# Two-layer block: attention, then retention, each followed by expert mixtures

A Trainium2 kernel in raw Bass, and a series of changes to it. Each change is traced through the code, then its result is given.

The kernel handles one of eight sequences per turn, and in a turn with `prev` true the layer 1 experts of the sequence before run in the same `mixture` as the layer 0 experts of the current one. PE writes projections, scores, transposes and expert products into eight PSUM banks; ACT and DVE read those banks and compute softmax, norms, router choices and rotations, while SP, ACT and the GPSIMD queue move rows by DMA. Within a turn attention runs over eight query tiles, the expert mixture over groups of four row tiles, and retention over eight chunks. Semaphore counts order every hand-over between engines, `link` orders dependent DVE instructions, and counts such as that of `chain` begin again at each turn.

## The inputs

The reference program's inputs, by name, type and shape:

~~~text
L0_attn_X: float32 [8, 1024, 128]
L0_attn_W_Q: float32 [128, 128]
L0_attn_W_K: float32 [128, 128]
L0_attn_W_V: float32 [128, 128]
L0_ffn_router_w: float32 [128, 8]
L0_ffn_router_b: float32 [8]
L0_ffn_we_gate: float32 [8, 128, 128]
L0_ffn_we_up: float32 [8, 128, 128]
L0_ffn_we_down: float32 [8, 128, 128]
L1_attn_W_Q: float32 [128, 1024]
L1_attn_W_K: float32 [128, 1024]
L1_attn_W_V: float32 [128, 1024]
L1_attn_gn_weight: float32 [128]
L1_attn_gn_bias: float32 [128]
L1_ffn_Wg: float32 [128, 32]
L1_ffn_W1: float32 [32, 128, 64]
L1_ffn_W2: float32 [32, 64, 128]
L1_ffn_W3: float32 [32, 128, 64]
L1_ffn_Ws1: float32 [128, 128]
L1_ffn_Ws2: float32 [128, 128]
L1_ffn_Ws3: float32 [128, 128]
~~~

## The kernel

This version passes the check below. Parts that the changes do not touch are left out, as marked.

~~~python
import numpy as np
import concourse.bass as bass
from concourse import mybir
from contextlib import ExitStack
F32 = mybir.dt.float32
F32R = mybir.dt.float32r
BF16 = mybir.dt.bfloat16
U32 = mybir.dt.uint32
I32 = mybir.dt.int32
ALU = mybir.AluOpType
ACT = mybir.ActivationFunctionType
AX = mybir.AxisListType
P = 128
B, T, D = 8, 1024, 128
NT = T // P
HALF = NT // 2
BANK = 512
EPS = 1e-5
E0, F0, K0 = 8, 128, 2
E1, F1, K1 = 32, 64, 4
CAP = 4 * (B * T * K1) // E1
H = 8
GAMMA = 0.96875
ROPE = 64
GROUPS = 16
GW = D // GROUPS
GRP = 4
TILES0 = -(-((T * K0 + E0 * (P - 1)) // P) // GRP) * GRP
TILES1 = -(-((T * K1 + E1 * (P - 1)) // P) // GRP) * GRP
DROP = 65536.0
YK = 16
XE, YE = 3, 3
HB = BANK // D
def constants():
# ... lines 35 to 42 left out
    return {
# ... lines 44 to 51 left out
        "c_iota": np.tile(np.arange(E1, dtype=np.float32), (P, 1)),
    }
def two_layer_block(nc, a, out):
    ctx = ExitStack()
    with ctx:
        def sb(name, shape, dt=F32):
            return ctx.enter_context(nc.sbuf_tensor(name, shape, dt))
        signals = []
        def signal(name):
            signals.append(ctx.enter_context(nc.semaphore(name)))
            return signals[-1]
        class Chain:
            def __init__(self, signal, eng):
                self.sem, self.eng, self.n = signal, eng, 0
            def link(self, ins):
                self.n += 1
                ins.then_inc(self.sem, 1)
                self.eng.wait_ge(self.sem, self.n)
# ... lines 70 to 162 left out
        psum = ctx.enter_context(nc.psum_tensor("psum", [P, 8 * BANK], F32))
        bank = [psum[:, i * BANK:(i + 1) * BANK] for i in range(8)]
        s_w = [ctx.enter_context(nc.semaphore(f"s_w{i}")) for i in range(3)]
        x_first = ctx.enter_context(nc.semaphore("x_first"))
        s_const = ctx.enter_context(nc.semaphore("s_const"))
        turn_over = ctx.enter_context(nc.semaphore("turn_over"))
        turn_next = ctx.enter_context(nc.semaphore("turn_next"))
        counted = ctx.enter_context(nc.semaphore("counted"))
        e_sent = [ctx.enter_context(nc.semaphore(f"e_sent{i}")) for i in range(2)]
        e_back = [[ctx.enter_context(nc.semaphore(f"e_back{i}_{j}")) for j in range(NT)] for i in range(2)]
# ... lines 173 to 246 left out
        rows_in = [nc.dram_tensor(f"rows_in{i}", (n * P, D), F32, kind="Internal").ap() for i, n in enumerate(n_tiles)]
        rows_out = [nc.dram_tensor(f"rows_out{i}", (n * P, D), F32, kind="Internal").ap() for i, n in enumerate(n_tiles)]
        rows_zero = [ctx.enter_context(nc.semaphore(f"rows_zero{i}")) for i in range(2)]
# ... lines 250 to 253 left out
        W = [F0, F1]
        CHUNK = lambda i: NT - 1 - i
        def gate_up_ps(work, n):
            layer = work[n][0]
            f = W[layer]
            first = 1 + n % 2 if layer else (1, 6)[n % 2]
            ps = psum[:, first * BANK:(first + GRP * 2 * f // BANK) * BANK]
            return ps, ps.rearrange("p (t u f) -> p t u f", u=2, f=f)
        def end_turn(eng, b):
            eng.drain().then_inc(turn_over, 1)
            eng.wait_ge(turn_next, b + 1)
            eng.sem_inc(counted, 1)
        def turns(eng, turn):
            turn(0, 0, False, True)
            with eng.Fori(0, B // 2 - 1) as pair:
                turn(pair * 2 + 1, 1, True, True)
                turn(pair * 2 + 2, 0, True, True)
            turn(B - 1, 1, True, False)
        PAIRS = [(t, t + 1) for t in range(0, NT, 2)]
        SUM0, SILU0, END0 = (12, 13, 14, 15), (15, 17), (16, 18)
        STATS1, ROOT1, NORM1 = (17, 19), 22, 22
        SUM1, SILU1, END1 = ((1, 1), (2, 3), (3, 2), (4, 1)), (3, 4), ((4, 2), (5, 2))
        STATS0, NORM0 = (NT - 2, 3), (NT - 1, 2)
        block = ctx.enter_context(nc.Block())
        @block.sync
        def _(sp):
            broadcast = lambda v, n: v.rearrange("(o e) -> o e", o=1).to_broadcast([P, n])
            loads = [
                [(ident[:], a["c_ident"]),
                 (wr0[:], a["L0_ffn_router_w"]), (br0[:], broadcast(a["L0_ffn_router_b"], E0)),
                 (wqkv0[:, 0, :], a["L0_attn_W_Q"]), (wqkv0[:, 1, :], a["L0_attn_W_K"]), (wqkv0[:, 2, :], a["L0_attn_W_V"]),
# ... lines 285 to 300 left out
            for n, part_loads in enumerate(loads):
                for dst, src in part_loads:
                    sp.dma_start(dst, src).then_inc(s_w[n], 16)
                if n == 1:
                    sp.wait_ge(s_const, 6)
# ... lines 306 to 309 left out
            def expert_rows(work, sent):
                for n, (layer, g) in enumerate(work):
                    if g == 0:
                        sp.wait_ge(e_sent[layer], sent[layer])
                    if n >= XE:
                        sp.wait_ge(m_x, n - XE + 1)
                    sp.dma_start(xe[n % XE][:], rows_in[layer][g * GRP * P:(g + 1) * GRP * P, :]
                                 .rearrange("(t p) d -> p t d", p=P)).then_inc(e_in[n % XE], 16)
            def store(b, par):
                sp.wait_ge(y_ready, 2)
                sp.dma_start(y_store[:, bass.ds(b * NT, NT), :], z[par][:]).then_inc(y_out, 16)
                sp.wait_ge(y_out, 16)
            def turn(b, par, prev, more):
                expert_rows(groups_of(0, 1) if prev else groups_of(0),
                            [b * (16 * NT * K0) + 16 * NT * K0, b * (16 * NT * K1)])
                if more:
                    if prev:
                        sp.wait_ge(y_ready, 2)
                    sp.dma_start(x[1 - par][:], x_load[:, bass.ds(b * NT + NT, NT), :]).then_inc(x_in, 16)
                if prev:
                    store(b - 1, 1 - par)
                end_turn(sp, b)
# ... lines 332 to 335 left out
        def _(pool):
# ... lines 337 to 345 left out
            def answers_stored(n):
                for j in range(YE):
                    pool.wait_ge(e_out[j], 16 * len(range(j, n, YE)))
            def fetch(layer, par, t):
                at, ring = slots[layer * (1 + par)], YK // chosen[layer]
                if t >= ring:
                    pool.wait_ge(m_sum[layer], t - ring + 1)
                for k in range(chosen[layer]):
                    n = k * NT + t
                    nc.gpsimd.indirect_dma_start(yk[:, t % ring * chosen[layer] + k, :], None, rows_out[layer],
                                                 bass.IndirectOffsetOnAxis(ap=at[:, n:n + 1], axis=0)
                                                 ).then_inc(e_back[layer][t], 16)
            def turn(b, par, prev, more):
                pool.wait_ge(r_slot[0], 1)
                if not prev:
# ... lines 361 to 387 left out
        def _(act):
            def layernorm(n):
                act.wait_ge(ln_var[n], 1)
                nc.scalar.activation(std[:], mv[:, :, 1], ACT.Sqrt, bias=eps[:, 0:1]).then_inc(ln_std[n], 1)
            def transposed(layer):
                for h in range(2):
                    act.wait_ge(xT_ps[layer], h + 1)
                    nc.scalar.copy(xT[:, h * BANK:(h + 1) * BANK], bank[h]).then_inc(xT_sb[layer], 1)
            def router_exp(layer):
                act.wait_ge(r_le[layer], 1)
                lo = E1 if layer == 0 else 0
                hi = E1 + chosen[layer]
                nc.scalar.activation(ex[:, :, lo:hi], le[:, :, lo:hi], ACT.Exp).then_inc(r_ex[layer], 1)
            def mixture(work, between):
                for i in range(len(work) + 3):
                    if i < len(work):
                        act.wait_ge(m_x, i + 1)
                        if i >= 2:
                            act.wait_ge(m_gu, i - 1)
                        nc.scalar.copy(xeT[:, i % 2, :], bank[0]).then_inc(m_xT, 1)
                    if 1 <= i <= len(work):
                        k = i - 1
                        act.wait_ge(m_gu, k + 1)
                        if k >= 2:
                            act.wait_ge(m_hm, k - 1)
                        ps, f = gate_up_ps(work, k)[1], W[work[k][0]]
                        nc.scalar.activation(sg[:, k % 2, 0:GRP * f].rearrange("p (t f) -> p t f", f=f),
                                             ps[:, :, 0, :], ACT.Silu).then_inc(m_sg, 1)
                    if i >= 3:
                        k = i - 3
                        layer, g = work[k]
                        act.wait_ge(m_d, k + 1)
                        if k >= YE:
                            act.wait_ge(e_out[k % YE], 16 * (k // YE))
                        nc.scalar.copy(ye[k % YE][:].rearrange("p t d -> p (t d)"), bank[4 + k % 2]).then_inc(m_y, 1)
                        act.wait_ge(m_y, k + 1)
                        act.dma_start(rows_out[layer][g * GRP * P:(g + 1) * GRP * P, :].rearrange("(t p) d -> p t d", p=P),
                                      ye[k % YE][:]).then_inc(e_out[k % YE], 16)
                    between(i)
            def mixture_silu(layer, h):
                act.wait_ge(m_sum[layer], (h + 1) * HALF)
                half = acc[:, h * HALF:(h + 1) * HALF, :]
                nc.scalar.activation(half, half, ACT.Silu).then_inc(m_g[layer], 1)
# ... lines 431 to 440 left out
            def group_norm():
                act.wait_ge(g_var, 1)
                nc.scalar.activation(gstd[:], gvar[:], ACT.Sqrt, bias=eps[:, 0:1]).then_inc(g_std, 1)
# ... lines 444 to 452 left out
            def chunk_hi(i):
                if i >= 2:
                    act.wait_ge(t_proj, 6 * (i - 1))
                c = CHUNK(i)
                nc.scalar.copy(x_hi[:, i % 2, :], xT[:, c * P:(c + 1) * P]).then_inc(t_hi, 1)
            def take_half(i, j):
                act.wait_ge(t_proj, 6 * i + j + 1)
                if i:
                    act.wait_ge(t_t, 4 * (i - 1) + (1, 3, 2, 4)[j])
                    act.wait_ge(t_q, i)
                nc.scalar.copy(rp[:, j // 2, (j % 2) * BANK:(j % 2 + 1) * BANK], bank[j % 2]).then_inc(t_raw, 1)
            def silu_q(i):
                act.wait_ge(t_rope, 4 * i + 2)
                if i >= 2:
                    act.wait_ge(t_g, 2 * (i - 1))
                nc.scalar.activation(rQ[i % 2][:], rp[:, 0, :], ACT.Silu).then_inc(t_q, 1)
            act.wait_ge(s_const, 6)
            layernorm(2)
            def turn(b, par, prev, more):
                transposed(0)
                for j in range(4):
                    act.wait_ge(a_proj, j + 1)
                    dst, h = (qT, kT)[j // 2], j % 2
                    nc.scalar.activation(dst[:, h * BANK:(h + 1) * BANK], bank[2 + j], ACT.Copy,
                                         scale=float(D) ** -0.5 if j < 2 else 1.0).then_inc(a_qk, 1)
                if prev:
                    group_norm()
# ... lines 480 to 517 left out
                silu_q(0)
                for i in range(NT):
                    if i + 2 < NT:
                        chunk_hi(i + 2)
                    for j in range(4):
                        act.wait_ge(t_t, 4 * i + j + 1)
                        dst, h = (rQT, rKT)[j % 2], j // 2
                        nc.scalar.activation(dst[:, h * BANK:(h + 1) * BANK], bank[2 + j % 2], ACT.Silu).then_inc(t_tT, 1)
                        if j == 1 and i + 1 < NT:
                            take_half(i + 1, 0)
                    if i + 1 < NT:
                        for j in range(1, 4):
                            take_half(i + 1, j)
# ... lines 531 to 545 left out
        def _(dve):
            chain = Chain(dve_done, dve)
            link = chain.link
            tt = nc.vector.tensor_tensor
            dve.wait_ge(s_w[0], 16 * n_loads[0])
            nc.vector.tensor_copy(before_h[:], before).then_inc(s_const, 1)
            dve.wait_ge(s_const, 6)
            def ln_stats_half(src, h):
                for t in range(h * HALF, (h + 1) * HALF):
                    ins = nc.vector.bn_stats(stats[:, t, :], src[:, t, :])
                return ins
            def ln_stats(n, src, first=True):
                if first:
                    ln_stats_half(src, 0)
                link(ln_stats_half(src, 1))
                for t in range(NT):
                    ins = nc.vector.bn_aggr(mv[:, t, :], stats[:, t, :])
                ins.then_inc(ln_var[n], 1)
            def ln_norm(n, src):
                dve.wait_ge(ln_std[n], 1)
                link(nc.vector.reciprocal(rstd[:], std[:]))
                for t in range(NT):
                    nc.vector.tensor_scalar(xn[n % 2][:, t, :], src[:, t, :], mv[:, t, 0:1], rstd[:, t:t + 1],
                                            ALU.subtract, ALU.mult).then_inc(ln_xn[n], 1)
            def router_logits(layer, b):
                n = experts[layer]
                dve.wait_ge(r_lg[layer], 1)
                ps = bank[7][:, 0:NT * n].rearrange("p (t e) -> p t e", e=n)
                if layer == 0:
                    ins = tt(lg[:, :, 0:n], ps, br0[:].unsqueeze(1).to_broadcast([P, NT, n]), ALU.add)
                else:
                    ins = nc.vector.tensor_copy(lg[:, :, 0:n], ps)
                ins.then_inc(r_ev[layer], 1)
                dve.wait_ge(r_ev[layer], 1)
            def router_choose(layer, b):
                n, k = experts[layer], chosen[layer]
                for t in range(NT):
                    ins = nc.vector.max(top[:, t, :], lg[:, t, 0:n])
                link(ins)
                largest = top[:, :, 0:1]
                if layer == 1:
                    tt(le[:, :, 0:n], lg[:, :, 0:n], largest.to_broadcast([P, NT, n]), ALU.subtract)
                tt(le[:, :, E1:E1 + k], top[:, :, 0:k], largest.to_broadcast([P, NT, k]), ALU.subtract).then_inc(r_le[layer], 1)
            def router_index(layer, b):
                n, k = experts[layer], chosen[layer]
                for t in range(NT):
                    ins = nc.vector.max_index(tix[:, t, :], top[:, t, :], lg[:, t, 0:n])
                link(ins)
                link(nc.vector.tensor_copy(tif[:], tix[:]))
            def router_hot(layer, b):
                n, k = experts[layer], chosen[layer]
                link(tt(hot[:, 0:k, 0:NT * n].rearrange("p k (t e) -> p k t e", e=n),
                        iota[:, 0:n].unsqueeze(1).unsqueeze(1).to_broadcast([P, k, NT, n]),
                        tif[:, :, 0:k].rearrange("p t k -> p k t").unsqueeze(3).to_broadcast([P, k, NT, n]), ALU.is_equal))
                m = NT * n
                if k == 2:
                    tt(mask_h[:, 0:m], hot[:, 0, 0:m], hot[:, 1, 0:m], ALU.add).then_inc(r_mask[layer], 1)
                else:
                    link(tt(pick[:, 0:2, 0:m], hot[:, 0:2, 0:m], hot[:, 2:4, 0:m], ALU.add))
                    tt(mask_h[:, 0:m], pick[:, 0, 0:m], pick[:, 1, 0:m], ALU.add).then_inc(r_mask[layer], 1)
# ... lines 606 to 645 left out
            def router_weights(layer, par):
                n, k = experts[layer], chosen[layer]
                dve.wait_ge(r_ex[layer], 1)
                among = ex[:, :, E1:E1 + k] if layer == 0 else ex[:, :, 0:n]
                link(nc.vector.tensor_reduce(esum[:], among, AX.X, ALU.add))
                link(nc.vector.reciprocal(rsum[:], esum[:]))
                w = wk[layer * (1 + par)][:, :, 0:k]
                link(tt(w, ex[:, :, E1:E1 + k], rsum[:].unsqueeze(2).to_broadcast([P, NT, k]), ALU.mult))
                if layer == 1:
                    dve.wait_ge(r_slot[1], 1)
                    link(nc.vector.tensor_scalar(over[:], over[:], -1.0, 1.0, ALU.mult, ALU.add))
                    link(tt(w, w, over[:].rearrange("p (k t) -> p t k", k=k), ALU.mult))
            def expert_table(layer):
                dve.wait_ge(r_row[layer], 1)
                nc.vector.tensor_scalar(etab[layer][:], ranks_ps[0:1, 0:n_tiles[layer]], float(D), None,
                                        ALU.mult).then_inc(r_tab[layer], 1)
            def mixture(work, between):
                for i in range(len(work) + 1):
                    if i < len(work):
                        dve.wait_ge(m_sg, i + 1)
                        if i >= 2:
                            dve.wait_ge(m_t, i - 1)
                        ps, f = gate_up_ps(work, i)[1], W[work[i][0]]
                        v = lambda q: q[:, i % 2, 0:GRP * f].rearrange("p (t f) -> p t f", f=f)
                        tt(v(hm), v(sg), ps[:, :, 1, :], ALU.mult).then_inc(m_hm, 1)
                    if i:
                        k = i - 1
                        f = W[work[k][0]]
                        dve.wait_ge(m_t, k + 1)
                        if k >= 2:
                            dve.wait_ge(m_d, k - 1)
                        cols = GRP * f
                        for half in range(P // f):
                            ins = nc.vector.tensor_copy(hT[0:f, k % 2, half * cols:(half + 1) * cols],
                                                        bank[3][half * f:(half + 1) * f, 0:cols])
                        ins.then_inc(m_hT, 1)
                    between(i)
            def sum_tiles(layer, par, tiles, back):
                k = chosen[layer]
                for j in range(k):
                    for t in tiles:
                        if j == 0:
                            dve.wait_ge(e_back[layer][t], back)
                        w = wk[layer * (1 + par)][:, t, j:j + 1]
                        src = yk[:, t % (YK // k) * k + j, :]
                        if j == 0 and layer == 0:
                            ins = nc.vector.tensor_scalar(acc[:, t, :], src, w, None, ALU.mult)
                        else:
                            ins = nc.vector.scalar_tensor_tensor(acc[:, t, :], src, w, z[par][:, t, :] if j == 0 else acc[:, t, :],
                                                                 ALU.mult, ALU.add)
                        if j == k - 1:
                            ins.then_inc(m_sum[layer], 1)
                    if j < k - 1:
                        link(ins)
            def end_block(layer, par, h):
                half = lambda v: v[:, h * HALF:(h + 1) * HALF, :]
                s, dst, ready = (z, x, x1_ready) if layer == 0 else (ret, z, y_ready)
                dve.wait_ge(m_g[layer], h + 1)
                link(tt(half(acc), half(acc), half(s[par]), ALU.mult))
                tt(half(dst[par]), half(acc), half(x[par]), ALU.add).then_inc(ready, 1)
                dve.wait_ge(ready, h + 1)
            def shared():
# ... lines 708 to 710 left out
            def group_norm_1(par, work):
                gdev, gsq = work
                r3 = grp(ret[par][:].rearrange("p t d -> p (t d)"))
                link(nc.vector.tensor_reduce(gsum[:], r3, AX.X, ALU.add))
                link(nc.vector.tensor_scalar(gsum[:], gsum[:], 1.0 / GW, None, ALU.mult))
                link(tt(grp(gdev), r3, one(gsum), ALU.subtract))
                link(tt(gsq, gdev, gdev, ALU.mult))
                link(nc.vector.tensor_reduce(gvar[:], grp(gsq), AX.X, ALU.add))
                nc.vector.tensor_scalar(gvar[:], gvar[:], 1.0 / GW, None, ALU.mult).then_inc(g_var, 1)
            def group_norm_2(par, work):
                gdev, gsq = work
                dve.wait_ge(g_std, 1)
                link(nc.vector.reciprocal(grs[:], gstd[:]))
                link(tt(grp(gdev), grp(gdev), one(grs), ALU.mult))
            def group_norm_3(par, work):
                gdev, gsq = work
                link(tt(ret[par][:], gdev.rearrange("p (t d) -> p t d", d=D), every(gnw), ALU.mult))
                link(tt(ret[par][:], ret[par][:], every(gnb), ALU.add))
            grp = lambda v: v.rearrange("p (g w) -> p g w", w=GW)
            one = lambda v: v[:].unsqueeze(2).to_broadcast([P, NT * GROUPS, GW])
            every = lambda v: v[:].unsqueeze(1).to_broadcast([P, NT, D])
            def chunk_lo(i):
                dve.wait_ge(t_hi, i + 1)
                if i >= 2:
                    dve.wait_ge(t_proj, 6 * (i - 1))
                c = CHUNK(i)
                tt(x_lo[:, i % 2, :], xT[:, c * P:(c + 1) * P], x_hi[:, i % 2, :], ALU.subtract).then_inc(t_lo, 1)
            def rope(i, j):
                c = CHUNK(i)
# ... lines 740 to 745 left out
                link(tt(x, x, cos[:, c, :].unsqueeze(1).to_broadcast([P, HB, ROPE]), ALU.mult))
                tt(x, x, rsn[:], ALU.add).then_inc(t_rope, 1)
                dve.wait_ge(t_rope, 4 * i + j + 1)
            def causal_part(i, h):
                dve.wait_ge(t_a, 2 * i + h + 1)
                if i:
                    dve.wait_ge(t_o, i)
                tt(rA[:, h * BANK:(h + 1) * BANK].rearrange("p (h k) -> p h k", h=HB),
                   bank[4].rearrange("p (h k) -> p h k", h=HB),
                   causal[:].unsqueeze(1).to_broadcast([P, HB, P]), ALU.mult).then_inc(t_am, 1)
            def add_state(i, h):
                half = slice(h * BANK, (h + 1) * BANK)
# ... lines 758 to 768 left out
            dve.wait_ge(x_first, 16)
            ln_stats(2, x[0])
            ln_norm(2, x[0])
            def turn(b, par, prev, more):
                if prev:
                    group_norm_1(1 - par, g_beside)
                router_logits(0, b)
                router_choose(0, b)
                router_index(0, b)
                router_hot(0, b)
                for q in range(NT + 2):
                    if q < NT:
                        dve.wait_ge(a_s, q + 1)
                        s_ps = psum[:, (q % 2) * 2 * BANK:(q % 2 + 1) * 2 * BANK]
                        nc.vector.tensor_reduce(nmx[:, q:q + 1], s_ps, AX.X, ALU.max, negate=True).then_inc(a_nmx, 1)
                    if q == 0:
                        for h in range(2):
                            dve.wait_ge(a_proj, 5 + h)
                            nc.vector.tensor_copy(v0[:, h * HALF:(h + 1) * HALF, :].rearrange("p t d -> p (t d)"),
                                                  bank[6 + h]).then_inc(a_v, 1)
                    if 1 <= q <= NT:
                        r = q - 1
                        dve.wait_ge(a_pT, 2 * r + 1)
                        if r >= 2:
                            dve.wait_ge(a_o, r - 1)
                        nc.vector.tensor_copy(pT[r % 2][:, 0:BANK], bank[4]).then_inc(a_pTd, 1)
                        dve.wait_ge(a_p, r + 1)
                        link(nc.vector.reciprocal(rden[:, r:r + 1], den[:, r:r + 1]))
                    if q >= 2:
                        r = q - 2
                        dve.wait_ge(a_o, r + 1)
                        nc.vector.tensor_scalar(z[par][:, r, :], bank[6][:, 0:D], rden[:, r:r + 1], None, ALU.mult).then_inc(a_od, 1)
                    if q == 2:
                        router_slots(0, 0)
                        router_values(0)
                        router_pick(0, 0)
                    if q == 3:
                        expert_table(0)
                        router_weights(0, 0)
                    if q == 4 and prev:
                        group_norm_2(1 - par, g_beside)
                    if q == 6 and prev:
                        group_norm_3(1 - par, g_beside)
                dve.wait_ge(a_od, NT)
                back0 = b * (16 * K0) + 16 * K0
                if prev:
                    def between(i):
                        if i in SUM0:
                            sum_tiles(0, 0, PAIRS[SUM0.index(i)], back0)
                        if i in END0:
                            end_block(0, par, END0.index(i))
                        if i == STATS1[0]:
                            ln_stats_half(x[par], 0)
                        if i == STATS1[1]:
                            ln_stats(1, x[par], first=False)
                        if i == NORM1:
                            ln_norm(1, x[par])
                    mixture(groups_of(0, 1), between)
                else:
                    mixture(groups_of(0), lambda i: None)
                    for tiles in PAIRS:
                        sum_tiles(0, 0, tiles, back0)
# ... lines 831 to 845 left out
                for i in range(NT):
                    if i + 2 < NT:
                        chunk_lo(i + 2)
                    for j in range(4):
# ... lines 850 to 876 left out
                        if prev and (i, j) in SUM1:
                            sum_tiles(1, 1 - par, PAIRS[SUM1.index((i, j))], b * (16 * K1))
                        if prev and (i, j) in END1:
                            end_block(1, 1 - par, END1.index((i, j)))
                    retained(i, par)
                end_turn(dve, b)
                chain.n = 0
            turns(dve, turn)
            group_norm_1((B - 1) % 2, g_behind)
            group_norm_2((B - 1) % 2, g_behind)
            group_norm_3((B - 1) % 2, g_behind)
            mixture(groups_of(1), lambda i: None)
            for h in range(2):
                for tiles in PAIRS[2 * h:2 * h + 2]:
                    sum_tiles(1, (B - 1) % 2, tiles, B * (16 * K1))
                end_block(1, (B - 1) % 2, h)
        @block.tensor
        def _(pe):
            mm, transpose = nc.tensor.matmul, nc.tensor.transpose
            pe.wait_ge(s_w[0], 16 * n_loads[0])
            pe.wait_ge(s_const, 6)
            def columns(z, n, w=P):
                return z[:, n * w:(n + 1) * w]
            def transposed(layer, ln=None):
                for h in range(2):
                    for t in range(HALF):
                        if ln is not None:
                            pe.wait_ge(ln, h * HALF + t + 1)
                        ins = transpose(columns(bank[h], t), xn[layer][:, h * HALF + t, :], ident[:])
                    ins.then_inc(xT_ps[layer], 1)
                pe.wait_ge(xT_sb[layer], 2)
            def router(layer, b):
                n = experts[layer]
                for t in range(NT):
                    ins = mm(columns(bank[7], t, n), columns(xT, t), wr[layer][:], start=True, stop=True)
                ins.then_inc(r_lg[layer], 1)
            def ranks(layer, b):
                n = experts[layer]
                m = NT * n
                pe.wait_ge(r_mask[layer], 1)
                mm(ranks_ps[:, 0:m], before_h[:], mask_h[:, 0:m], start=True, stop=False)
                for j in range(1, NT):
                    mm(ranks_ps[:, j * n:m], ones_h[:], mask_h[:, 0:m - j * n], start=False, stop=j == NT - 1)
                for t in range(NT):
                    ins = mm(ranks_ps[:, m:m + n], ones_h[:], columns(mask_h, t, n), start=t == 0, stop=t == NT - 1)
                ins.then_inc(r_rank[layer], 1)
            def expert_row(layer):
                n = n_tiles[layer]
                pe.wait_ge(r_read[layer], 1)
                pe.wait_ge(r_col[layer], 1)
                mm(ranks_ps[0:1, 0:n], ecol[:], ident[:, 0:n], start=True, stop=True).then_inc(r_row[layer], 1)
            def rows(i):
                pe.wait_ge(e_in[i % XE], 16 * (i // XE + 1))
                if i:
                    pe.wait_ge(m_xT, i)
                for t in range(GRP):
                    ins = transpose(columns(bank[0], t), xe[i % XE][:, t, :], ident[:])
                ins.then_inc(m_x, 1)
            def mixture(work, ahead=0):
                expert = {}
                def read_experts(i):
                    layer, g = work[i]
                    _, expert[i] = nc.values_load_multi_w_load_instructions(
                        etab[layer][0:1, g * GRP:(g + 1) * GRP], engines=[mybir.EngineType.PE], min_val=0,
                        max_val=(experts[layer] - 1) * D,
                        skip_runtime_bounds_check_because="router_slots keeps every tile's expert within the experts")
                def gate_and_up(i):
                    layer, g = work[i]
                    pe.wait_ge(m_xT, i + 1)
                    if i >= 2:
                        pe.wait_ge(m_hm, i - 1)
                    if layer == 0 and i == 1:
                        pe.wait_ge(a_od, NT)
                    f = W[layer]
                    ps = gate_up_ps(work, i)[0]
                    weights = gu[layer][:].rearrange("p e f -> p (e f)")
                    for t in range(GRP):
                        at = expert[i][t] * 2 if layer == 0 else expert[i][t]
                        ins = mm(columns(ps, t, 2 * f), columns(xeT[:, i % 2, :], t), weights[:, bass.ds(at, 2 * f)],
                                 start=True, stop=True)
                    ins.then_inc(m_gu, 1)
                def hidden(i):
                    pe.wait_ge(m_hm, i + 1)
                    if i:
                        pe.wait_ge(m_hT, i)
                    for t in range(GRP * W[work[i][0]] // P):
                        ins = transpose(columns(bank[3], t), columns(hm[:, i % 2, :], t), ident[:])
                    ins.then_inc(m_t, 1)
                def answers(i):
                    layer, g = work[i]
                    f = W[layer]
                    pe.wait_ge(m_hT, i + 1)
                    if i >= 2:
                        pe.wait_ge(m_y, i - 1)
                    weights = dn[layer][:].rearrange("p e d -> p (e d)")
                    for t in range(GRP):
                        per = P // f
                        at = t % per * (GRP // per) + t // per
                        ins = mm(columns(bank[4 + i % 2], t), columns(hT[0:f, i % 2, :], at),
                                 weights[:, bass.ds(expert[i][t], D)], start=True, stop=True)
                    ins.then_inc(m_d, 1)
                read_experts(0)
                for i in range(len(work) + 3):
                    if ahead <= i < len(work):
                        rows(i)
                    if 1 <= i <= len(work):
                        gate_and_up(i - 1)
                    if 2 <= i < len(work) + 2:
                        hidden(i - 2)
                    if i >= 3:
                        answers(i - 3)
                    if i + 1 < len(work):
                        read_experts(i + 1)
            def shared():
                for h in range(2):
                    mm(bank[2 + 2 * h], gus[:, 0, :], columns(xT, h, BANK), start=True, stop=True)
                    mm(bank[3 + 2 * h], gus[:, 1, :], columns(xT, h, BANK), start=True, stop=True).then_inc(z_gu, 1)
                pe.wait_ge(r_ev[1], 1)
                for h in range(2):
                    pe.wait_ge(z_h, h + 1)
                    for t in range(HALF):
                        ins = mm(columns(bank[6 + h], t), columns(zT[h], t), dns[:], start=True, stop=True)
                    ins.then_inc(z_d, 1)
            def turn(b, par, prev, more):
                transposed(0, None if prev else ln_xn[2])
                router(0, b)
                for j in range(4):
                    mm(bank[2 + j], wqkv0[:, j // 2, :], columns(xT, j % 2, BANK), start=True, stop=True).then_inc(a_proj, 1)
                def project_v(h):
                    if h == 1:
                        pe.wait_ge(r_ev[0], 1)
                    for t in range(HALF):
                        ins = mm(columns(bank[6 + h], t), columns(xT, h * HALF + t), wqkv0[:, 2, :], start=True, stop=True)
                    ins.then_inc(a_proj, 1)
                def scores(q):
                    if q == 0:
                        pe.wait_ge(a_qk, 4)
                    if q >= 2:
                        pe.wait_ge(a_p, q - 1)
                    for h in range(2):
                        ins = mm(bank[(q % 2) * 2 + h], columns(qT, q), columns(kT, h, BANK), start=True, stop=True)
                    ins.then_inc(a_s, 1)
                def attend(q):
                    pe.wait_ge(a_pTd, q + 1)
                    pe.wait_ge(a_pTa, q + 1)
                    if q == 1:
                        expert_row(0)
                    if q:
                        pe.wait_ge(a_od, q)
                    for k in range(NT):
                        ins = mm(bank[6][:, 0:D], columns(pT[q % 2], k), v0[:, k, :], start=k == 0, stop=k == NT - 1)
                    ins.then_inc(a_o, 1)
                project_v(0)
                scores(0)
                project_v(1)
                for q in range(NT):
                    if q + 1 < NT:
                        scores(q + 1)
                    pe.wait_ge(a_p, q + 1)
                    if q:
                        pe.wait_ge(a_pTd, q)
                        pe.wait_ge(a_pTa, q)
                    for h in range(2):
                        for k in range(HALF):
                            ins = transpose(columns(bank[4 + h], k), columns(pr[q % 2], h * HALF + k), ident[:])
                        ins.then_inc(a_pT, 1)
                    if q == 0:
                        pe.wait_ge(a_v, 2)
                        ranks(0, b)
                    if q:
                        attend(q - 1)
                rows(0)
                attend(NT - 1)
                pe.wait_ge(r_tab[0], 1)
                if not prev:
                    pe.wait_ge(s_w[1], 16 * n_loads[1])
                mixture(groups_of(0, 1) if prev else groups_of(0), ahead=1)
                transposed(1, ln_xn[1])
                if not prev:
                    pe.wait_ge(s_w[2], 16 * n_loads[2])
                router(1, b)
                shared()
                def project(i, j):
                    n = 6 * i + j
                    if n >= 2:
                        before_j = (j - 2) % 6
                        bi = i if j >= 2 else i - 1
                        if before_j >= 4:
                            pe.wait_ge(t_v, 2 * bi + before_j - 3)
                        else:
                            pe.wait_ge(t_raw, 4 * bi + before_j + 1)
                    if j == 0:
                        pe.wait_ge(t_lo, i + 1)
                    half = slice((j % 2) * BANK, (j % 2 + 1) * BANK)
                    mm(bank[j % 2], x_hi[:, i % 2, :], w1_hi[:, j // 2, half], start=True, stop=False)
                    mm(bank[j % 2], x_hi[:, i % 2, :], w1_lo[:, j // 2, half], start=False, stop=False)
                    mm(bank[j % 2], x_lo[:, i % 2, :], w1_hi[:, j // 2, half], start=False, stop=True).then_inc(t_proj, 1)
                def transpose_half(i, j):
                    q_or_k, h = j % 2, j // 2
                    pe.wait_ge(t_rope, 4 * i + 2 * q_or_k + h + 1)
                    if 4 * i + j >= 2:
                        pe.wait_ge(t_tT, 4 * i + j - 1)
                    for k in range(HB):
                        ins = transpose(columns(bank[2 + q_or_k], k), columns(rp[:, q_or_k, :], h * HB + k), ident[:])
                    ins.then_inc(t_t, 1)
                def products(i, h):
                    pe.wait_ge(t_tT, 4 * i + 2 * h + 2)
                    if 2 * i + h:
                        pe.wait_ge(t_am, 2 * i + h)
                    for k in range(HB):
                        m = h * HB + k
                        ins = mm(columns(bank[4], k), columns(rQT, m), columns(rKT, m), start=True, stop=True)
                    ins.then_inc(t_a, 1)
                def state(i, h):
                    pe.wait_ge(t_q, i + 1)
                    pe.wait_ge(t_vs, i + 1)
                    if i:
                        pe.wait_ge(t_gs, 2 * (i - 1) + h + 1)
                    for k in range(HB):
                        m = h * HB + k
                        ins = mm(columns(bank[5 + h], k), columns(rQ[i % 2], m), columns(rV[i % 2], m), start=True, stop=True)
                    ins.then_inc(t_g, 1)
                def across(i):
                    if i:
                        pe.wait_ge(t_tT, 4 * i + 4)
                        pe.wait_ge(t_gs, 2 * i)
                        pe.wait_ge(t_od, i)
                        if i == 1:
                            pe.wait_ge(r_read[1], 1)
                        if i == 2:
                            pe.wait_ge(r_tab[1], 1)
                    else:
                        pe.wait_ge(r_ev[1], 1)
                        return
                    for m in range(H):
                        mm(bank[7][:, 0:D], columns(rKT, m), columns(rS[i % 2], m), start=m == 0, stop=False)
                def within(i):
                    pe.wait_ge(t_vs, i + 1)
                    pe.wait_ge(t_am, 2 * i + 2)
                    for m in range(H):
                        ins = mm(bank[7][:, 0:D], columns(rA, m), columns(rV[i % 2], m), start=(i == 0 and m == 0), stop=m == H - 1)
                    ins.then_inc(t_o, 1)
# ... lines 1119 to 1123 left out
                project(1, 1)
                pe.wait_ge(z_y, 2)
                for j in range(4):
                    transpose_half(0, j)
                for i in range(NT):
                    more = i + 1 < NT
                    steps = [lambda: products(i, 0), lambda: products(i, 1),
                             lambda: more and state(i, 0), lambda: more and state(i, 1),
                             lambda: across(i), lambda: within(i)]
                    if not more:
                        steps = [steps[j] for j in (0, 4, 1, 2, 3, 5)]
                    for j in range(6):
                        steps[j]()
                        if more and j < 4:
                            project(i + 1, j + 2)
                        if (i, j) in ((1, 1), (2, 1)):
                            pe.wait_ge(t_od, i)
                        if (i, j) == (1, 1):
# ... lines 1142 to 1153 left out
_INS = ['L0_attn_X', 'L0_attn_W_Q', 'L0_attn_W_K', 'L0_attn_W_V', 'L0_ffn_router_w', 'L0_ffn_router_b',
# ... lines 1155 to 1157 left out
def kernel(**inputs):
# ... lines 1159 to 1163 left out
    aps = {name: nc.dram_tensor(name, v.shape, mybir.dt.from_np(v.dtype), kind="ExternalInput").ap()
           for name, v in arrays.items()}
    out = nc.dram_tensor("out", (B, T, D), F32, kind="ExternalOutput").ap()
# ... lines 1167 to 1169 left out
~~~

## The check

Each version is built for the chip and then run in the instruction-level simulator with its race detector on. The run must end, and the outputs must be finite and agree with the reference within bounds. A version can fail by a data race (a PSUM bank conflict among them), a semaphore race, a deadlock, NaN or inf, wrong values, a read of memory that it has not written, or a refusal by the build. The simulator fills memory that was never written with NaN and refuses most reads of bytes that still belong to an earlier tile.

## Change 1, to the kernel above

~~~diff
--- before.py
+++ after.py
@@ -722,8 +722,6 @@
                 dve.wait_ge(g_std, 1)
                 link(nc.vector.reciprocal(grs[:], gstd[:]))
                 link(tt(grp(gdev), grp(gdev), one(grs), ALU.mult))
-            def group_norm_3(par, work):
-                gdev, gsq = work
                 link(tt(ret[par][:], gdev.rearrange("p (t d) -> p t d", d=D), every(gnw), ALU.mult))
                 link(tt(ret[par][:], ret[par][:], every(gnb), ALU.add))
             grp = lambda v: v.rearrange("p (g w) -> p g w", w=GW)
@@ -805,10 +803,8 @@
                     if q == 3:
                         expert_table(0)
                         router_weights(0, 0)
-                    if q == 4 and prev:
+                    if q == 5 and prev:
                         group_norm_2(1 - par, g_beside)
-                    if q == 6 and prev:
-                        group_norm_3(1 - par, g_beside)
                 dve.wait_ge(a_od, NT)
                 back0 = b * (16 * K0) + 16 * K0
                 if prev:
@@ -884,7 +880,6 @@
             turns(dve, turn)
             group_norm_1((B - 1) % 2, g_behind)
             group_norm_2((B - 1) % 2, g_behind)
-            group_norm_3((B - 1) % 2, g_behind)
             mixture(groups_of(1), lambda i: None)
             for h in range(2):
                 for tiles in PAIRS[2 * h:2 * h + 2]:
@@ -925,14 +920,7 @@
                 pe.wait_ge(r_read[layer], 1)
                 pe.wait_ge(r_col[layer], 1)
                 mm(ranks_ps[0:1, 0:n], ecol[:], ident[:, 0:n], start=True, stop=True).then_inc(r_row[layer], 1)
-            def rows(i):
-                pe.wait_ge(e_in[i % XE], 16 * (i // XE + 1))
-                if i:
-                    pe.wait_ge(m_xT, i)
-                for t in range(GRP):
-                    ins = transpose(columns(bank[0], t), xe[i % XE][:, t, :], ident[:])
-                ins.then_inc(m_x, 1)
-            def mixture(work, ahead=0):
+            def mixture(work):
                 expert = {}
                 def read_experts(i):
                     layer, g = work[i]
@@ -940,13 +928,18 @@
                         etab[layer][0:1, g * GRP:(g + 1) * GRP], engines=[mybir.EngineType.PE], min_val=0,
                         max_val=(experts[layer] - 1) * D,
                         skip_runtime_bounds_check_because="router_slots keeps every tile's expert within the experts")
+                def rows(i):
+                    pe.wait_ge(e_in[i % XE], 16 * (i // XE + 1))
+                    if i:
+                        pe.wait_ge(m_xT, i)
+                    for t in range(GRP):
+                        ins = transpose(columns(bank[0], t), xe[i % XE][:, t, :], ident[:])
+                    ins.then_inc(m_x, 1)
                 def gate_and_up(i):
                     layer, g = work[i]
                     pe.wait_ge(m_xT, i + 1)
                     if i >= 2:
                         pe.wait_ge(m_hm, i - 1)
-                    if layer == 0 and i == 1:
-                        pe.wait_ge(a_od, NT)
                     f = W[layer]
                     ps = gate_up_ps(work, i)[0]
                     weights = gu[layer][:].rearrange("p e f -> p (e f)")
@@ -977,7 +970,7 @@
                     ins.then_inc(m_d, 1)
                 read_experts(0)
                 for i in range(len(work) + 3):
-                    if ahead <= i < len(work):
+                    if i < len(work):
                         rows(i)
                     if 1 <= i <= len(work):
                         gate_and_up(i - 1)
@@ -1045,12 +1038,12 @@
                         ranks(0, b)
                     if q:
                         attend(q - 1)
-                rows(0)
                 attend(NT - 1)
+                pe.wait_ge(a_od, NT)
                 pe.wait_ge(r_tab[0], 1)
                 if not prev:
                     pe.wait_ge(s_w[1], 16 * n_loads[1])
-                mixture(groups_of(0, 1) if prev else groups_of(0), ahead=1)
+                mixture(groups_of(0, 1) if prev else groups_of(0))
                 transposed(1, ln_xn[1])
                 if not prev:
                     pe.wait_ge(s_w[2], 16 * n_loads[2])
@@ -1098,7 +1091,6 @@
                     ins.then_inc(t_g, 1)
                 def across(i):
                     if i:
-                        pe.wait_ge(t_tT, 4 * i + 4)
                         pe.wait_ge(t_gs, 2 * i)
                         pe.wait_ge(t_od, i)
                         if i == 1:
@@ -1130,8 +1122,6 @@
                     steps = [lambda: products(i, 0), lambda: products(i, 1),
                              lambda: more and state(i, 0), lambda: more and state(i, 1),
                              lambda: across(i), lambda: within(i)]
-                    if not more:
-                        steps = [steps[j] for j in (0, 4, 1, 2, 3, 5)]
                     for j in range(6):
                         steps[j]()
                         if more and j < 4:
~~~

The change folds `group_norm_3` into `group_norm_2` at `q == 5`, moves `rows(0)` into `mixture` behind a wait on `a_od`, drops the `t_tT` wait in `across`, and uses one step order for all chunks. Two things are to be checked: whether `rKT` is complete before `across` reads it, and whether `bank[0]` and `bank[6]` are free when `rows` and `gate_and_up` write them.

From chunk 1 on `across(i)` reads all eight head blocks of `rKT`. ACT writes half 0 at j = 1 and half 1 at j = 3, so both are there when `t_tT` is 4i + 4. `products(i, 1)` waits for `4 * i + 2 * h + 2`, which is 4i + 4 for h = 1. In the one order left it is step 1 and `across` step 4 of every chunk, the last included, on one PE queue. `rKT` is therefore complete, and in this order the dropped wait would repeat a count already met.

`bank[0]` last held the scores of q = 6. PE's last pass waits for `a_p` at 8, and DVE raises `a_od` to 8 at q = 9, behind its maximum over those scores. The instruction that raises it is the one that reads `bank[6]` for r = 7. `pe.wait_ge(a_od, NT)` now stands ahead of `mixture`, hence ahead of `rows(0)` and of `gate_and_up(1)`, which writes banks 6 and 7. `attend(NT - 1)`, which DVE needs for the eighth count, is issued before that wait, so both banks are free and no circle forms.

Verdict: it passes the check.

Result: the version passed the check.

## Change 2, on top of change 1

~~~diff
--- before.py
+++ after.py
@@ -271,7 +271,7 @@
             turn(B - 1, 1, True, False)
         PAIRS = [(t, t + 1) for t in range(0, NT, 2)]
         SUM0, SILU0, END0 = (12, 13, 14, 15), (15, 17), (16, 18)
-        STATS1, ROOT1, NORM1 = (17, 19), 22, 22
+        STATS1, ROOT1, NORM1 = 19, 21, 22
         SUM1, SILU1, END1 = ((1, 1), (2, 3), (3, 2), (4, 1)), (3, 4), ((4, 2), (5, 2))
         STATS0, NORM0 = (NT - 2, 3), (NT - 1, 2)
         block = ctx.enter_context(nc.Block())
@@ -550,14 +550,10 @@
             dve.wait_ge(s_w[0], 16 * n_loads[0])
             nc.vector.tensor_copy(before_h[:], before).then_inc(s_const, 1)
             dve.wait_ge(s_const, 6)
-            def ln_stats_half(src, h):
-                for t in range(h * HALF, (h + 1) * HALF):
+            def ln_stats(n, src):
+                for t in range(NT):
                     ins = nc.vector.bn_stats(stats[:, t, :], src[:, t, :])
-                return ins
-            def ln_stats(n, src, first=True):
-                if first:
-                    ln_stats_half(src, 0)
-                link(ln_stats_half(src, 1))
+                link(ins)
                 for t in range(NT):
                     ins = nc.vector.bn_aggr(mv[:, t, :], stats[:, t, :])
                 ins.then_inc(ln_var[n], 1)
@@ -771,19 +767,14 @@
                 if prev:
                     group_norm_1(1 - par, g_beside)
                 router_logits(0, b)
-                router_choose(0, b)
-                router_index(0, b)
-                router_hot(0, b)
+                for h in range(2):
+                    dve.wait_ge(a_proj, 5 + h)
+                    nc.vector.tensor_copy(v0[:, h * HALF:(h + 1) * HALF, :].rearrange("p t d -> p (t d)"), bank[h]).then_inc(a_v, 1)
                 for q in range(NT + 2):
                     if q < NT:
                         dve.wait_ge(a_s, q + 1)
                         s_ps = psum[:, (q % 2) * 2 * BANK:(q % 2 + 1) * 2 * BANK]
                         nc.vector.tensor_reduce(nmx[:, q:q + 1], s_ps, AX.X, ALU.max, negate=True).then_inc(a_nmx, 1)
-                    if q == 0:
-                        for h in range(2):
-                            dve.wait_ge(a_proj, 5 + h)
-                            nc.vector.tensor_copy(v0[:, h * HALF:(h + 1) * HALF, :].rearrange("p t d -> p (t d)"),
-                                                  bank[6 + h]).then_inc(a_v, 1)
                     if 1 <= q <= NT:
                         r = q - 1
                         dve.wait_ge(a_pT, 2 * r + 1)
@@ -796,6 +787,10 @@
                         r = q - 2
                         dve.wait_ge(a_o, r + 1)
                         nc.vector.tensor_scalar(z[par][:, r, :], bank[6][:, 0:D], rden[:, r:r + 1], None, ALU.mult).then_inc(a_od, 1)
+                    if q == 0:
+                        router_choose(0, b)
+                        router_index(0, b)
+                        router_hot(0, b)
                     if q == 2:
                         router_slots(0, 0)
                         router_values(0)
@@ -813,10 +808,8 @@
                             sum_tiles(0, 0, PAIRS[SUM0.index(i)], back0)
                         if i in END0:
                             end_block(0, par, END0.index(i))
-                        if i == STATS1[0]:
-                            ln_stats_half(x[par], 0)
-                        if i == STATS1[1]:
-                            ln_stats(1, x[par], first=False)
+                        if i == STATS1:
+                            ln_stats(1, x[par])
                         if i == NORM1:
                             ln_norm(1, x[par])
                     mixture(groups_of(0, 1), between)
@@ -995,15 +988,14 @@
                 router(0, b)
                 for j in range(4):
                     mm(bank[2 + j], wqkv0[:, j // 2, :], columns(xT, j % 2, BANK), start=True, stop=True).then_inc(a_proj, 1)
-                def project_v(h):
-                    if h == 1:
-                        pe.wait_ge(r_ev[0], 1)
+                for h in range(2):
                     for t in range(HALF):
-                        ins = mm(columns(bank[6 + h], t), columns(xT, h * HALF + t), wqkv0[:, 2, :], start=True, stop=True)
+                        ins = mm(columns(bank[h], t), columns(xT, h * HALF + t), wqkv0[:, 2, :], start=True, stop=True)
                     ins.then_inc(a_proj, 1)
                 def scores(q):
                     if q == 0:
                         pe.wait_ge(a_qk, 4)
+                        pe.wait_ge(a_v, 2)
                     if q >= 2:
                         pe.wait_ge(a_p, q - 1)
                     for h in range(2):
@@ -1019,9 +1011,7 @@
                     for k in range(NT):
                         ins = mm(bank[6][:, 0:D], columns(pT[q % 2], k), v0[:, k, :], start=k == 0, stop=k == NT - 1)
                     ins.then_inc(a_o, 1)
-                project_v(0)
                 scores(0)
-                project_v(1)
                 for q in range(NT):
                     if q + 1 < NT:
                         scores(q + 1)
@@ -1034,7 +1024,6 @@
                             ins = transpose(columns(bank[4 + h], k), columns(pr[q % 2], h * HALF + k), ident[:])
                         ins.then_inc(a_pT, 1)
                     if q == 0:
-                        pe.wait_ge(a_v, 2)
                         ranks(0, b)
                     if q:
                         attend(q - 1)
~~~

The change projects V into `bank[0]` and `bank[1]` ahead of `scores(0)`, runs router choice after the first score maximum, and computes `ln_stats(1, x[par])` in one piece. Two things are to be checked: whether both `v0` copies finish reading before `scores(0)` overwrites those banks, and whether the logits in `bank[7]` are read before any later write there without the `r_ev[0]` wait.

The V matmuls write `bank[0]` and `bank[1]` after `transposed` has waited for `xT_sb` at 2, so ACT has emptied them. They raise `a_proj` from 4 to 5 and 6. DVE waits for these counts, copies each bank into `v0` and raises `a_v`; the copies stand before the `q` loop and need no `a_s`. `scores(0)`, the next writer of the two banks, waits for `a_v` at 2. The Trainium skill's page "PSUM — Partial Sum Buffer" states that an increment attached to an engine instruction fires on completion, so both reads are over.

`router_logits` reads the logits in `bank[7]`, raises `r_ev[0]`, and DVE waits for it before the first V copy. `a_v` at 2 thus also shows that the logits are read. Between `router` and `scores(0)` PE writes only banks 0 to 5, so any later write to `bank[7]` follows that wait. `ranks` waits for `r_mask[0]`, which DVE raises at q = 0 after `a_s` at 1, a count `scores(0)` gives first. `STATS1`, 19, follows the last `END0` step, 18.

Verdict: it passes the check.

Result: the version passed the check.

## Change 3, to the kernel above

~~~diff
--- before.py
+++ after.py
@@ -1011,6 +1011,7 @@
                 def scores(q):
                     if q == 0:
                         pe.wait_ge(a_qk, 4)
+                        pe.wait_ge(a_v, 2)
                     if q >= 2:
                         pe.wait_ge(a_p, q - 1)
                     for h in range(2):
@@ -1026,9 +1027,7 @@
                     for k in range(NT):
                         ins = mm(bank[6][:, 0:D], columns(pT[q % 2], k), v0[:, k, :], start=k == 0, stop=k == NT - 1)
                     ins.then_inc(a_o, 1)
-                project_v(0)
                 scores(0)
-                project_v(1)
                 for q in range(NT):
                     if q + 1 < NT:
                         scores(q + 1)
@@ -1041,7 +1040,6 @@
                             ins = transpose(columns(bank[4 + h], k), columns(pr[q % 2], h * HALF + k), ident[:])
                         ins.then_inc(a_pT, 1)
                     if q == 0:
-                        pe.wait_ge(a_v, 2)
                         ranks(0, b)
                     if q:
                         attend(q - 1)
~~~

The change removes the calls `project_v(0)` and `project_v(1)` and moves the wait for `a_v` from before `ranks` into `scores(0)`. Two things are to be checked: whether `a_proj` reaches the counts 5 and 6 for which the `v0` copies wait, and whether `a_v` can reach 2 before `scores(0)` has raised `a_s`.

`a_proj` is raised four times, by the matmuls under `for j in range(4)`. The two further increments stand in `project_v`, which nothing calls any more, so the `v0` copies' waits for 5 and 6 cannot be met. On DVE these copies are under `if q == 0`, after `dve.wait_ge(a_s, q + 1)` and the maximum. The missing increments are thus a second fault, one wait further on.

`scores(0)` is the call that first raises `a_s`, on its second matmul. It now begins with `pe.wait_ge(a_qk, 4)` and `pe.wait_ge(a_v, 2)`. `a_v` is raised only by the two copies, and DVE runs them after its wait for `a_s` at 1.

In the first turn ACT raises `a_qk` to 4 and PE stops at `a_v`, which is 0 of 2. DVE finishes `router_hot`, enters the loop and stops at `a_s`, which is 0 of 1. PE needs DVE's copies, and DVE needs PE's scores before it may reach them. The circle closes on these two waits before DVE tests `a_proj`: a deadlock.

Verdict: it deadlocks.

Result: the version deadlocked.

~~~text
DeadlockException: Deadlock detected!
simulate(): machine quiescent with 52 timeline(s) still parked — deadlock:
  core 0 I-1612: parked on DeviceAcquire { device: Engine { engine: Activation, component: WAIT_STAGE }, role: OTHER, parts: DeviceParts { mask: 65535, mode: 0 } }
  core 0 I-1612: parked on SemWait { wait: SyncWait { sync_type: semaphore, id: 175, ant_name: Some("a_nmx"), wait_mode: sem_ge_imm, wait_value: Some(1), wait_reg: None }, receive_overhead_ns: 8 }
  core 0 I-1614: parked on DeviceAcquire { device: Engine { engine: Activation, component: WAIT_STAGE }, role: OTHER, parts: DeviceParts { mask: 65535, mode: 0 } }
  core 0 I-1616: parked on DeviceAcquire { device: Engine { engine: Activation, component: WAIT_STAGE }, role: OTHER, parts: DeviceParts { mask: 65535, mode: 0 } }
[cut]
~~~

## Change 4, on top of change 2

~~~diff
--- before.py
+++ after.py
@@ -1059,10 +1059,10 @@
                     if 4 * i + j >= 2:
                         pe.wait_ge(t_tT, 4 * i + j - 1)
                     for k in range(HB):
-                        ins = transpose(columns(bank[2 + q_or_k], k), columns(rp[:, q_or_k, :], h * HB + k), ident[:])
+                        ins = transpose(columns(bank[2 + j % 2], k), columns(rp[:, j // 2, :], j % 2 * HB + k), ident[:])
                     ins.then_inc(t_t, 1)
                 def products(i, h):
-                    pe.wait_ge(t_tT, 4 * i + 2 * h + 2)
+                    pe.wait_ge(t_tT, 4 * i + 3 + h)
                     if 2 * i + h:
                         pe.wait_ge(t_am, 2 * i + h)
                     for k in range(HB):
~~~

The change makes `transpose_half` take both Q halves of `rp` before both K halves and makes `products` wait for `t_tT` at `4 * i + 3 + h`. Two things are to be checked: whether each transposed half is copied to the matching half of `rQT` or `rKT`, and whether the `t_rope` wait in `transpose_half` covers the half of `rp` it reads.

`transpose_half` now reads `rp[:, j // 2, :]` at half j % 2 and writes `bank[2 + j % 2]`. In order of j the sources are Q half 0, Q half 1, K half 0, K half 1. ACT still takes `dst, h = (rQT, rKT)[j % 2], j // 2`, so its destinations are `rQT` half 0, `rKT` half 0, `rQT` half 1, `rKT` half 1. At j = 1 the second Q half lands in `rKT`, and at j = 2 the first K half lands in `rQT`. Each bank is right; each of these two destinations is wrong.

The `t_rope` waits, still from `q_or_k` and `h`, are 4i + 1, 4i + 3, 4i + 2 and 4i + 4 for j = 0 to 3. The halves now read need 4i + 1 to 4i + 4 in turn. At j = 2 the wait is one short, but PE passed 4i + 3 at j = 1, so every half is rotated when read.

With all counts met, `products(i, 0)` multiplies Q heads 0 to 3 by Q heads 4 to 7, and `products(i, 1)` multiplies K by K. The outputs are wrong.

Verdict: it gives wrong values.

Result: the version gave wrong values.

~~~text
output 0 (8, 1024, 128): relative error 4.345e-01 (under 2e-2 is asked for); farthest at (0, 179, 29): -5.004167079925537 for 4.999115467071533
~~~

## Change 5, on top of change 1

~~~diff
--- before.py
+++ after.py
@@ -1070,10 +1070,10 @@
                     if 4 * i + j >= 2:
                         pe.wait_ge(t_tT, 4 * i + j - 1)
                     for k in range(HB):
-                        ins = transpose(columns(bank[2 + q_or_k], k), columns(rp[:, q_or_k, :], h * HB + k), ident[:])
+                        ins = transpose(columns(bank[2 + j % 2], k), columns(rp[:, j // 2, :], j % 2 * HB + k), ident[:])
                     ins.then_inc(t_t, 1)
                 def products(i, h):
-                    pe.wait_ge(t_tT, 4 * i + 2 * h + 2)
+                    pe.wait_ge(t_tT, 4 * i + 3 + h)
                     if 2 * i + h:
                         pe.wait_ge(t_am, 2 * i + h)
                     for k in range(HB):
@@ -1119,10 +1119,11 @@
                     transpose_half(0, j)
                 for i in range(NT):
                     more = i + 1 < NT
-                    steps = [lambda: products(i, 0), lambda: products(i, 1),
-                             lambda: more and state(i, 0), lambda: more and state(i, 1),
+                    if more:
+                        state(i, 0)
+                    steps = [lambda: products(i, 0), lambda: products(i, 1), lambda: more and state(i, 1),
                              lambda: across(i), lambda: within(i)]
-                    for j in range(6):
+                    for j in range(5):
                         steps[j]()
                         if more and j < 4:
                             project(i + 1, j + 2)
~~~

The change makes `transpose_half` take both Q halves of `rp` before both K halves, changes the `t_tT` wait in `products`, and issues `state(i, 0)` first in each chunk but the last. Two things are to be checked: whether the waits of `state(i, 0)` can be met at its new place, and whether each transposed half is copied to the matching half of `rQT` or `rKT`.

`state(i, 0)` waits for `t_q` at i + 1, for `t_vs` at i + 1 and, from chunk 1 on, for `t_gs` at 2i - 1. Of the printed calls it overtakes the two `products`, which raise only `t_a`, and `project(i + 1, 2)` and `project(i + 1, 3)`, which raise only `t_proj`. For chunk 0 `silu_q(0)` stands ahead of ACT's loop. The move puts no increment that `state` names behind its own wait, and `state` reads `rQ` and `rV`, not the transposed halves.

`transpose_half` now reads `rp[:, j // 2, :]` at half j % 2 into `bank[2 + j % 2]`: Q half 0, Q half 1, K half 0, K half 1. ACT's copy is unchanged, `dst, h = (rQT, rKT)[j % 2], j // 2`, so the four go to `rQT` half 0, `rKT` half 0, `rQT` half 1 and `rKT` half 1. At j = 1 a Q half goes into `rKT`, and at j = 2 a K half goes into `rQT`.

The new wait `4 * i + 3 + h` counts copies and cannot see where they went. `products(0, 0)` already multiplies Q heads 0 to 3 by Q heads 4 to 7, and `products(0, 1)` K by K, so the outputs are wrong.

Verdict: it gives wrong values.

Result: the version gave wrong values.

~~~text
output 0 (8, 1024, 128): relative error 4.345e-01 (under 2e-2 is asked for); farthest at (0, 179, 29): -5.004168510437012 for 4.999115943908691
~~~
